# A change to a kernel

A Trainium2 kernel in raw Bass. Each change is traced through the code before it is run; then its result is given, and at the end why.

## The inputs

The reference program's inputs, by name, type and shape:

~~~text
x: float32 [100000, 128]
src: int32 [50000]
dst: int32 [50000]
edge_attr_16: float32 [50000, 16]
edge_weight: float32 [50000]
L0_gnn_Ws: float32 [3, 128, 128]
L0_gnn_bs: float32 [3, 128]
L0_gnn_gammas: float32 [3, 128]
L0_gnn_betas: float32 [3, 128]
L1_gnn_wpool1: float32 [128, 128]
L1_gnn_bpool1: float32 [128]
L1_gnn_wself1: float32 [128, 128]
L1_gnn_weve1: float32 [128, 128]
L1_gnn_wconv1: float32 [2]
L1_gnn_bconv1: float32 [1]
L1_gnn_bias1: float32 [128]
L1_gnn_wpool2: float32 [128, 128]
L1_gnn_bpool2: float32 [128]
L1_gnn_wself2: float32 [128, 128]
L1_gnn_weve2: float32 [128, 128]
L1_gnn_wconv2: float32 [2]
L1_gnn_bconv2: float32 [1]
L1_gnn_bias2: float32 [128]
L2_gnn_W1_l: float32 [128, 128]
L2_gnn_W1_r: float32 [128, 128]
L2_gnn_b1: float32 [128]
L2_gnn_W2_l: float32 [128, 128]
L2_gnn_W2_r: float32 [128, 128]
L2_gnn_b2: float32 [128]
L3_gnn_Wl: float32 [128, 128]
L3_gnn_bl: float32 [128]
L3_gnn_Wr: float32 [128, 128]
L3_gnn_br: float32 [128]
L3_gnn_We: float32 [16, 128]
L3_gnn_att: float32 [4, 32]
L3_gnn_bias: float32 [128]
L3_gnn_gamma: float32 [128]
L3_gnn_beta: float32 [128]
~~~

## The kernel

This version passes the check below. Parts that the changes do not touch are left out, as marked.

~~~python
from contextlib import ExitStack
import concourse.bass as bass
from concourse import mybir
F32 = mybir.dt.float32
I32 = mybir.dt.int32
U8 = mybir.dt.uint8
ALU = mybir.AluOpType
ACT = mybir.ActivationFunctionType
AX = mybir.AxisListType
P = 128
D = 128
T = 8
# ... lines 13 to 26 left out
        self.node_chunks = -(-n_nodes // CH)
        self.edge_chunks = -(-n_edges // CH)
# ... lines 29 to 38 left out
def used_before(c, lag):
    return not isinstance(c, int) or c >= lag
def sweep(eng, chunks, full, step, peeled=1):
# ... lines 42 to 66 left out
    def sb(self, name, shape, dt=F32):
        return self.stack.enter_context(self.nc.sbuf_tensor(f"{self.name}_{name}", shape, dt))
    def ps(self, name, shape):
        return self.stack.enter_context(self.nc.psum_tensor(f"{self.name}_{name}", shape, F32))
    def sem(self, name):
        s = self.nc.alloc_semaphore(f"{self.name}_{name}")
        self.sems.append(s)
        return s
# ... lines 75 to 82 left out
def rsqrt(dve, y, x, tmp, step, base):
    yi = y.bitcast(I32)
    dve.tensor_scalar(yi, x.bitcast(I32), 1, None, ALU.logical_shift_right).then_inc(step, 1)
# ... lines 86 to 95 left out
def load_constants(nc, a, k):
# ... lines 97 to 114 left out
    with Phase(nc, "const") as ph:
# ... lines 116 to 138 left out
        with nc.Block() as block:
# ... lines 140 to 145 left out
            def _(pool):
# ... lines 147 to 154 left out
                pool.affine_select(out=k["ident"][:, :], in_=k["ident"][:, :], compare_op=ALU.not_equal,
                                   fill=1.0, base=0, pattern=[[-1, P]], channel_multiplier=1).then_inc(ident_made, 1)
                pool.affine_select(out=k["flip"][:, :], in_=k["flip"][:, :], compare_op=ALU.not_equal,
                                   fill=1.0, base=1 - P, pattern=[[1, P]], channel_multiplier=1).then_inc(ident_made, 1)
# ... lines 159 to 205 left out
def edge_rows_load(eng, out, src, sh, lag, sem):
    whole, head = sh.e // P, sh.e % P
# ... lines 208 to 219 left out
def index_tables(nc, a, k, dram, sh):
# ... lines 221 to 223 left out
    with Phase(nc, "index") as ph:
# ... lines 225 to 255 left out
        with nc.Block() as block:
            @block.gpsimd
            def _(pool):
# ... lines 259 to 265 left out
                pool.memset(k["edge_idx"][:, sh.edge_chunks, :, :], 0).then_inc(filled, 1)
# ... lines 267 to 272 left out
            def _(sp):
# ... lines 274 to 282 left out
                sp.dma_start(dram["degree"].rearrange("(p c) o -> p (c o)", p=P), zero[:, :]).then_inc(zeroed, 16)
                whole = (groups - 1) * P * P
                for i, (rows, out) in enumerate(((dst_rows, dp[1:1 + sh.edges_padded]), (ew_rows, dram["edge_ew"]),
                                                 (mask_rows, dram["run_mask"][1:1 + sh.edges_padded]))):
                    sp.wait_ge(rows_out, i + 1)
                    sp.dma_start(out[0:whole].rearrange("(g t e) -> t g e", t=P, e=P), rows[:, 0:groups - 1, :]).then_inc(padded, 16)
# ... lines 289 to 296 left out
            def _(dve):
# ... lines 298 to 306 left out
                outs = {"dst": dst_tab[:, :], "same": same_tab[:, :], "ew": k["ew_tab"][:, :], "src": k["edge_idx"][:, 0:sh.edge_chunks, 0, :],
                        "place": k["edge_idx"][:, 0:sh.edge_chunks, 1, :], "near": k["dst_idx"][:, 0:sh.edge_tiles]}
# ... lines 309 to 376 left out
class RowNorm:
# ... lines 378 to 391 left out
    def take(self, dve, z, n, slot):
        for j in range(T):
            ins = dve.bn_stats(self.stats[0:n, slot + j, :], z[0:n, j, :])
        if slot + T == self.slots:
# ... lines 396 to 413 left out
    def take_root(self, act, turn, eps):
        act.wait_ge(self.var_ready, turn + 1)
        act.activation(self.rooted_var[:, :], self.tmp[:, 1, :], ACT.Sqrt, bias=eps[:, 0:1]).then_inc(self.rooted, 1)
# ... lines 417 to 423 left out
    def apply(self, act, out, z, n, slot):
        for j in range(T):
            at = slot + j
# ... lines 427 to 429 left out
class GatNodes:
    def __init__(self, ph, k, dram, sh, table, out):
        self.ph, self.k, self.sums_dram, self.sh, self.table, self.out = ph, k, dram["sums_gat"], sh, table, out
# ... lines 433 to 443 left out
    def load(self, sp, t, pair, scattered):
        ph, sh = self.ph, self.sh
        for b in range(2):
            sp.wait_ge(self.z1_done[b], t + 1)
            sp.sem_inc(ph.gate, 1)
        for s, n in enumerate(scattered):
            if not isinstance(n, int) or n > 0:
                sp.wait_ge(ph.scattered[s], 16 * T * n)
                sp.sem_inc(ph.gate, 1)
        for b in range(2):
            c = pair * 2 + b
            sp.dma_start(self.sums[b][0:sh.rows(c), :, :], node_rows(self.sums_dram, c, sh)).then_inc(self.sums_in[b], 16)
        for b in range(2):
            c = pair * 2 + b
            sp.wait_ge(self.z2_done[b], t + 1)
            sp.sem_inc(ph.gate, 1)
            sp.dma_start(self.x[b][0:sh.rows(c), :, :], node_rows(self.table, c, sh)).then_inc(self.x_in[b], 16)
# ... lines 461 to 478 left out
    def store_past(self, act, t, past):
        for b in range(2):
            act.wait_ge(self.out_ready[b], t + 1)
            act.sem_inc(self.ph.gate, 1)
# ... lines 483 to 489 left out
    def scalar(self, act, t, pair, past):
        rows, past_rows = self.pair_rows(pair), self.pair_rows(past)
        self.gelu(act, t, rows)
        self.root2(act, t)
        self.norm2(act, t, past_rows)
        self.root1(act, t)
        self.norm1(act, t, rows, 0)
        self.store_past(act, t, past)
        self.norm1(act, t, rows, 1)
    def scalar_end(self, act, t, past):
# ... lines 500 to 502 left out
        for b in range(2):
            act.wait_ge(self.stored[b], 16 * t + 32)
            act.sem_inc(self.ph.gate, 1)
# ... lines 506 to 550 left out
    def vector(self, dve, t, pair, past):
        rows = self.pair_rows(pair)
        self.last_norm(dve, t, self.pair_rows(past)[1])
        self.add_x(dve, t, rows)
        self.end_norm(dve, t)
        self.first_norm(dve, t, rows)
        self.add_beta(dve, t, rows)
        self.end_first_norm(dve, t)
        self.scale_add(dve, t, rows, 0)
        self.take_second(dve, t, rows)
        self.scale_add(dve, t, rows, 1)
class Norm:
    def __init__(self, ph, name, slots, newton=False, copies=1):
# ... lines 564 to 569 left out
        self.step = ph.sem(f"{name}_step")
# ... lines 571 to 574 left out
    def take(self, dve, z, n, slot):
        for j in range(T):
            ins = dve.bn_stats(self.stats[0:n, slot + j, :], z[0:n, j, :])
# ... lines 578 to 608 left out
    def take_root(self, act, turn, eps):
        act.wait_ge(self.var_ready, turn + 1)
        act.activation(self.root[:, :], self.tmp[:, 1, :], ACT.Sqrt, bias=eps[:, 0:1], scale=1.0 / D).then_inc(self.rooted, 1)
    def apply(self, act, out, z, n, slot, copy=0):
        for j in range(T):
            at = slot + j
# ... lines 615 to 617 left out
class NodePhase(Phase):
    def __init__(self, nc, name, sh, streams, out):
        super().__init__(nc, name)
        self.sh, self.streams, self.out_dram = sh, streams, out
    def __enter__(self):
# ... lines 623 to 625 left out
        self.gate = self.sem("gate")
        self.out_ready = self.sem("out_ready")
        return self
    def load_program(self, sp, free):
        def step(c, b, q):
            n = self.sh.rows(c)
            for name, src in self.streams.items():
                if used_before(c, 2):
                    for sem, per in free[name]:
                        sp.wait_ge(sem, per * (c - 1))
                        sp.sem_inc(self.gate, 1)
                sp.dma_start(self.buf[name][b][0:n, :, :], node_rows(src, c, self.sh)).then_inc(self.landed[name][b], 16)
        self.node_sweep(sp, step)
    def node_sweep(self, eng, step):
        sweep(eng, self.sh.node_chunks, self.sh.node_chunks - 1, step)
    def have(self, eng, name, b, q):
        eng.wait_ge(self.landed[name][b], 16 * q + 16)
def norm_nodes(nc, k, dram, sh, name, table, x0, out, scale_row, shift_row):
    pairs = sh.node_pairs
    with NodePhase(nc, name, sh, {"y": table, "x0": x0}, out) as ph:
# ... lines 646 to 651 left out
        def pair_units(eng, unit):
            unit(0, 0)
            unit(1, 1)
            with eng.Fori(1, pairs // 2) as q:
# ... lines 656 to 664 left out
        with nc.Block() as block:
# ... lines 666 to 669 left out
            def _(pe):
                def unit(m, par):
                    for c, b, i, n in chunks(m, par):
                        if not isinstance(m, int) or m >= 2:
# ... lines 674 to 688 left out
            def _(dve):
# ... lines 690 to 696 left out
                def unit(m, par):
                    for c, b, i, n in chunks(m, par):
                        ph.have(dve, "y", b, m)
                        if not isinstance(m, int) or m >= 2:
# ... lines 701 to 703 left out
                    if not isinstance(m, int) or m >= 1:
# ... lines 705 to 708 left out
            def _(act):
                def unit(m, par):
                    ln.take_root(act, m, k["ln_eps"])
                    act.wait_ge(ln.ready, m + 1)
                    for c, b, i, n in chunks(m, par):
                        if not isinstance(m, int) or m >= 2:
# ... lines 715 to 726 left out
def merged_sweep(eng, k, sh, edge_unit, node_unit, first_behind=2):
    full, last = sh.edge_pairs, sh.node_pairs - 1
    def ready(j):
        at = slice(j, j + 1) if isinstance(j, int) else bass.ds(j, 1)
        return eng.value_load(k["ready"][0:1, at], min_val=0, max_val=last)
    def nodes(first, end, scattered):
        with eng.If(first < end):
            with eng.Fori(first, end) as m:
                node_unit(m, scattered)
        with eng.Else():
            pass
    def slot_counts(par, q):
# ... lines 739 to 745 stand in the diff
    for q in range(2):
        unit(0, q)
        unit(1, q)
# ... lines 749 to 758 stand in the diff
    nodes(ready(full), last, all_slots)
    node_unit(last, all_slots)
def fused_sweep(eng, k, sh, unit, turn=None):
    full, turns, last = sh.edge_pairs, sh.turns, sh.node_pairs - 1
    def slot_counts(par, q):
        return [q, q, q, q] if par else [q, q, q - 1, q - 1]
    def step(par, q, halves=4, back=4):
        j = 2 * q + par
        fused = not isinstance(j, int) or j >= 3
        unit(j, par, q, halves, back, 2 * j - 6 if fused else None, slot_counts(*before(par, q)))
    step(0, 0, back=0)
# ... lines 770 to 772 left out
    with eng.Fori(2, full // 2) as q:
        step(0, q)
        step(1, q)
    step(0, full // 2, halves=2)
    step(1, full // 2, halves=0, back=2)
    if turn is None:
        return
    all_slots = [(sh.edge_chunks + 3 - b) // 4 for b in range(4)]
# ... lines 781 to 783 left out
    with eng.If(turns + 2 < end):
        with eng.Fori(turns + 2, end) as t:
# ... lines 786 to 790 left out
def pair_at(eng, k, sh, t):
    at = slice(t, t + 1) if isinstance(t, int) else bass.ds(t, 1)
    return eng.value_load(k["turn_pair"][0:1, at], min_val=0, max_val=sh.node_pairs - 2)
def wait_from(eng, sem, n):
    if not isinstance(n, int) or n > 0:
        eng.wait_ge(sem, n)
class Conv(Phase):
    def __init__(self, nc, name, k, dram, sh, table, sums, out, streams, turn_banks, out_banks, fill=None, wide=D):
        super().__init__(nc, name)
        self.fill_table, self.fill_row = fill if fill else (None, None)
        self.wide = wide
        self.k, self.dram, self.sh, self.table, self.out_dram, self.streams = k, dram, sh, table, out, streams
        self.node_sums, self.turn_banks, self.out_banks = sums, turn_banks, out_banks
    def __enter__(self):
# ... lines 805 to 807 left out
        self.idx = [self.sb(f"idx{b}", [P, 2 * T], I32) for b in range(8)]
        self.result = [self.sb(f"result{b}", [P, T, D]) for b in range(4)]
        self.gate = self.sem("gate")
        self.slots = self.sem("slots")
        self.gathered = [self.sem(f"gathered{b}") for b in range(4)]
        self.scattered = [self.sem(f"scattered{b}") for b in range(4)]
# ... lines 814 to 830 left out
        for sem, n in semaphores:
# ... lines 832 to 834 left out
    def pool_program(self, pool):
        sh, k = self.sh, self.k
        nodes_end = pool.to_reg(sh.n - 1)
        def copy_indices(c, s):
            pool.tensor_copy(self.idx[s][:, :], k["edge_idx"][:, bass.ds(c, 1), :, :].rearrange("p o a t -> p (o a t)")).then_inc(self.slots, 1)
        def gather(c, s):
            b = s % 4
            if used_before(c, 4):
                pool.wait_ge(self.e_turned, 2 * c - 6)
                pool.sem_inc(self.gate, 1)
                if self.wide > D:
                    pool.wait_ge(self.src_taken, c - 3)
                    pool.sem_inc(self.gate, 1)
            pool.wait_ge(self.slots, c + 1)
            pool.sem_inc(self.gate, 1)
            for t in range(T):
                pool.indirect_dma_start(self.rows[b][:, t, :], None, self.table[:, :],
                                        bass.IndirectOffsetOnAxis(self.idx[s][:, t:t + 1], 0)).then_inc(self.gathered[b], 16)
        def scatter(c, s):
            b = s % 4
            pool.wait_ge(self.e_out_read, 2 * c + 2)
            pool.sem_inc(self.gate, 1)
            for t in range(T):
                pool.indirect_dma_start(self.node_sums[:, :], bass.IndirectOffsetOnAxis(self.idx[s][:, T + t:T + t + 1], 0),
                                        self.result[b][:, t, :], None, bounds_check=nodes_end,
                                        oob_is_err=False).then_inc(self.scattered[b], 16)
        def step(q, s):
            c = 8 * q + s
            if not isinstance(c, int) or c + 2 < sh.edge_chunks:
                if used_before(c, 6):
                    pool.wait_ge(self.scattered[(s + 2) % 4], (2 * q + ((s - 6) // 4 + 1)) * (16 * T))
                    pool.sem_inc(self.gate, 1)
                copy_indices(c + 2, (s + 2) % 8)
            gather(c, s)
            if s % 2:
                for back in (5, 4):
                    if used_before(c, back):
                        scatter(c - back, (s - back) % 8)
        copy_indices(0, 0)
        copy_indices(1, 1)
        whole = (sh.edge_chunks - 1) // 8
        for s in range(8):
            step(0, s)
        with pool.Fori(1, whole) as q:
            for s in range(8):
                step(q, s)
        for c in range(8 * whole, sh.edge_chunks):
            step(c // 8, c % 8)
        for c in range(sh.edge_chunks - 5, sh.edge_chunks):
            scatter(c, c % 8)
        for b in range(4):
            pool.wait_ge(self.scattered[b], 16 * T * ((sh.edge_chunks + 3 - b) // 4))
# ... lines 887 to 906 left out
    def result_free(self, eng, par, q, i):
        if i % 2 == 0 and (not isinstance(q, int) or q >= 1):
            eng.wait_ge(self.scattered[2 * par + i // 2], 16 * T * q)
    def load_nodes(self, sp, m, scattered):
        for name in sorted(self.streams, key=lambda name: name == "sums"):
            for b in range(2):
                c = m * 2 + b
                if name == "y":
                    sp.wait_ge(self.nodes_turned, 2 * m + b + 1)
                    sp.sem_inc(self.gate, 1)
                if name in self.used:
                    sp.wait_ge(self.used[name], 2 * m + b + 1)
                    sp.sem_inc(self.gate, 1)
                if name == "sums" and b == 0:
                    for s, n in enumerate(scattered):
                        if not isinstance(n, int) or n > 0:
                            sp.wait_ge(self.scattered[s], 16 * T * n)
                            sp.sem_inc(self.gate, 1)
# ... lines 925 to 932 left out
    def all_filled(self, sp):
        if self.fill_table is not None:
            sp.wait_ge(self.filled, 16 * self.sh.node_chunks)
# ... lines 936 to 983 left out
    def store_before(self, act, m, out):
        act.wait_ge(self.finished, 2 * m + 2)
        act.sem_inc(self.gate, 1)
        if isinstance(m, int):
# ... lines 988 to 1005 left out
def scan_start(eng, done, states, g, i):
    if isinstance(g, int) and g == 0:
# ... lines 1008 to 1010 left out
class GcnEdges:
    def __init__(self, ph, weight, bias, scale_shift):
        self.ph, self.weight, self.bias, self.scale_shift = ph, weight, bias, scale_shift
# ... lines 1014 to 1027 left out
    def sync(self, sp, j, par, q, halves, back):
        for b in range(halves // 2):
            if not isinstance(j, int) or j >= 1:
                sp.wait_ge(self.weighted, 4 * j + 2 * b - 2)
                sp.sem_inc(self.ph.gate, 1)
            sp.dma_start(self.w_all[b][:, :], self.weights[bass.ds(j * (2 * CH) + b * CH, CH)].partition_broadcast(P)).then_inc(self.w_in[b], 16)
    def tensor(self, pe, j, par, q, halves, back):
# ... lines 1035 to 1040 left out
        if halves == 0 and self.scale_shift is None:
            pe.wait_ge(self.summed, 2 * self.ph.sh.edge_chunks)
# ... lines 1043 to 1048 left out
    def take_src_dinv(self, act, j, par, q, halves):
        for b in range(halves // 2):
            act.wait_ge(self.ph.gathered[2 * par + b], 16 * T * q + 16 * T)
            act.activation(self.src_dinv[:, bass.ds(j * (2 * T) + b * T, T)], self.ph.rows[2 * par + b][:, :, D], ACT.Copy).then_inc(self.ph.src_taken, 1)
    def sync_end(self, sp):
        if self.scale_shift is not None:
            return
        whole, end = (self.groups - 1) * P * P, self.ph.sh.edges_padded
        out = self.ph.dram["edge_w"]
        sp.wait_ge(self.w_in_rows, 1)
        sp.dma_start(out[0:whole].rearrange("(g t e) -> t g e", t=P, e=P), self.w_rows[:, 0:self.groups - 1, :]).then_inc(self.w_out, 16)
        sp.dma_start(out[whole:end].rearrange("(t e) -> t e", e=P), self.w_rows[0:self.tail, self.groups - 1, :]).then_inc(self.w_out, 16)
        sp.wait_ge(self.w_out, 32)
    def make_weights(self, dve):
        dve.wait_ge(self.ph.src_taken, self.ph.sh.edge_chunks)
# ... lines 1064 to 1069 left out
    def scalar(self, act, j, par, q, halves, back):
        ph, ss = self.ph, self.scale_shift
        if ss is None:
            self.take_src_dinv(act, j, par, q, halves)
            return
        for i in range(halves):
            g = 4 * j + i
            bank = ph.e_turn[i % ph.turn_banks]
            act.wait_ge(ph.e_turned, g + 1)
            act.activation(bank[:, :], bank[:, :], ACT.Identity, bias=ss[:, 1:2], scale=ss[:, 0:1]).then_inc(ph.e_turn_read, 1)
    def weigh(self, dve, j, i):
        ph, g = self.ph, 4 * j + i
# ... lines 1082 to 1087 left out
    def vector(self, dve, j, par, q, halves, back):
        ph = self.ph
        making = halves == 0 and self.scale_shift is None
        if making:
            self.make_weights(dve)
        if back:
            wait_from(dve, ph.e_out_read, 4 * j - 4)
            dve.tensor_copy(self.scales[:, 0:back * H], ph.k["dinv_slot"][:, bass.ds((j - 1) * (2 * T), back * H)]).then_inc(self.scales_set, 1)
        for i in range(4):
            g = 4 * j + i
            if i < halves:
                self.weigh(dve, j, i)
            if i < back:
                dve.wait_ge(ph.e_multiplied, g - 3)
                dve.wait_ge(self.scales_set, j)
                result_of_tiles(dve, ph, par, q, i, self.scales, self.bias)
            if i < halves:
                dve.wait_ge(self.weighted, g + 1)
                start = scan_start(dve, self.summed, self.sums, g, i)
                dve.tensor_tensor_scan(self.sums[:, i, :], ph.k["same_run"][:, bass.ds(j * (4 * HALF) + i * HALF, HALF)],
                                       ph.e_turn[i % ph.turn_banks][:, :], start, ALU.mult, ALU.add).then_inc(self.summed, 1)
        if making:
            self.weights_to_rows(dve)
def result_of_tiles(dve, ph, par, q, i, scales, bias):
    par, q = before(par, q)
# ... lines 1113 to 1117 left out
class EveEdges:
    def __init__(self, ph, no):
        k = ph.k
        self.ph = ph
# ... lines 1122 to 1129 left out
    def sync(self, sp, j, par, q, halves, back):
        pass
# ... lines 1132 to 1134 left out
        ph = self.ph
# ... lines 1136 to 1170 left out
    def scalar(self, act, j, par, q, halves, back):
        ph = self.ph
# ... lines 1173 to 1182 left out
        def begin(i):
            g = 4 * j + i
            wait_from(act, self.lo_done, g - 1)
            act.sem_inc(ph.gate, 1)
            act.activation(self.begin[:, i % 2, :], ph.k["same_run"][:, bass.ds(j * (4 * HALF) + i * HALF, HALF)], ACT.Copy,
# ... lines 1188 to 1202 left out
    def vector(self, dve, j, par, q, halves, back):
        ph = self.ph
# ... lines 1205 to 1213 left out
        def scans(i):
# ... lines 1215 to 1218 left out
            dve.tensor_tensor_scan(self.hi[:, i % 2, :], ph.k["same_run"][:, bass.ds(j * (4 * HALF) + i * HALF, HALF)], self.bank[i % 2][:, :],
# ... lines 1220 to 1229 left out
class SageEdges:
    def __init__(self, ph, weight, bias):
        self.ph, self.weight, self.bias = ph, weight, bias
# ... lines 1233 to 1235 left out
    def sync(self, sp, j, par, q, halves, back):
        pass
# ... lines 1238 to 1246 left out
    def scalar(self, act, j, par, q, halves, back):
        pass
    def vector(self, dve, j, par, q, halves, back):
        ph = self.ph
        if back:
            wait_from(dve, ph.e_out_read, 4 * j - 4)
            dve.tensor_copy(self.scales[:, 0:back * H], ph.k["inv_count"][:, bass.ds((j - 1) * (2 * T), back * H)]).then_inc(self.scales_set, 1)
        for i in range(4):
            g = 4 * j + i
            if i < back:
                dve.wait_ge(ph.e_multiplied, g - 3)
                dve.wait_ge(self.scales_set, j)
                result_of_tiles(dve, ph, par, q, i, self.scales, self.bias)
            if i < halves:
                dve.wait_ge(ph.e_turned, g + 1)
                start = scan_start(dve, self.summed, self.sums, g, i)
                dve.tensor_tensor_scan(self.sums[:, i, :], ph.k["same_run"][:, bass.ds(j * (4 * HALF) + i * HALF, HALF)],
                                       ph.e_turn[i % ph.turn_banks][:, :], start, ALU.mult, ALU.add).then_inc(self.summed, 1)
class GcnNodes:
    def __init__(self, ph, no, scale_shift, next_scale_shift, as_rows):
        self.ph, self.no, self.scale_shift, self.next_ss, self.as_rows = ph, no, scale_shift, next_scale_shift, as_rows
# ... lines 1268 to 1289 left out
        ph = self.ph
# ... lines 1291 to 1299 left out
    def tensor_end(self, pe):
        last = self.ph.sh.node_chunks - 2
# ... lines 1302 to 1307 left out
    def scalar(self, act, m, scattered):
        ph = self.ph
        ph.turned_to_sbuf(act, m, self.scale_shift)
        self.finish_scalar(act, m)
    def finish_scalar(self, act, m):
        ph = self.ph
# ... lines 1314 to 1322 left out
    def vector(self, dve, m, scattered):
        ph, k = self.ph, self.ph.k
        dve.wait_ge(ph.n_out_read, 4 * m + 4)
        for b in range(2):
            n = ph.sh.rows(m * 2 + b)
            column = bass.ds((ph.sh.node_chunks - 1) - m * 2 - b, 1)
# ... lines 1329 to 1357 left out
    def vector_end(self, dve):
        ph, k, sh = self.ph, self.ph.k, self.ph.sh
        gamma, beta = k[f"gamma{self.no}"], k[f"beta{self.no}"]
        mean, sq, var, m2, root = (self.small[:, i:i + 1] for i in range(5))
        ss, step, gram = self.next_ss, self.bn_step, self.gram
        dve.wait_ge(self.gram_done, sh.node_chunks + 3)
# ... lines 1364 to 1380 left out
        if self.last:
# ... lines 1382 to 1385 left out
            dve.wait_ge(self.gram_done, sh.node_chunks + 5)
# ... lines 1387 to 1391 left out
        self.ph, self.weight, self.finish = ph, weight, finish
# ... lines 1393 to 1401 left out
        self.ph.multiply_nodes(pe, m, self.weight, add="x0" if self.finish == "norm" else None)
# ... lines 1403 to 1411 left out
    def vector(self, dve, m, scattered):
        ph = self.ph
        norm = self.finish == "norm"
        self.finish_vector(dve, m)
        for i in range(4):
            b = i // 2
            n = ph.sh.rows(m * 2 + b)
            half = slice(H * (i % 2), H * (i % 2) + H)
            ph.multiplied_node(dve, m, i)
            if i % 2 == 0:
                ph.have(dve, "sums", m, b)
                dve.wait_ge(ph.finished, 2 * m + b + 1)
            dve.tensor_tensor(self.z[b][0:n, half, :], ph.node_out(i, n), ph.buf["sums"][b][0:n, half, :], ALU.add).then_inc(ph.n_out_read, 1)
            if i % 2:
                ph.read_node(dve, m, i)
                dve.sem_inc(ph.used["sums"], 1)
                if norm:
                    ins = self.ln.take(dve, self.z[b], n, b * T)
                else:
                    dve.sem_inc(self.z_done, 1)
        if norm:
            ins.then_inc(self.ln.step, 1)
            dve.wait_ge(self.ln.ready, m + 1)
            self.ln.solve_var(dve, m + 1)
# ... lines 1436 to 1440 left out
    def scalar(self, act, m, scattered):
        self.ph.turned_to_sbuf(act, m)
        self.finish_scalar(act, m)
    def finish_scalar(self, act, m):
        ph = self.ph
# ... lines 1446 to 1457 left out
def run_conv(nc, ph, edges, nodes):
    k, sh = ph.k, ph.sh
    with nc.Block() as block:
# ... lines 1461 to 1465 left out
        def _(sp):
            merged_sweep(sp, k, sh, lambda *u: edges.sync(sp, *u), lambda *u: ph.load_nodes(sp, *u))
# ... lines 1468 to 1470 left out
        def _(pe):
            nodes.tensor_start(pe)
            merged_sweep(pe, k, sh, lambda *u: edges.tensor(pe, *u), lambda *u: nodes.tensor(pe, *u))
            nodes.tensor_end(pe)
        @block.scalar
        def _(act):
            merged_sweep(act, k, sh, lambda *u: edges.scalar(act, *u), lambda *u: nodes.scalar(act, *u))
# ... lines 1478 to 1480 left out
        def _(dve):
            nodes.vector_start(dve)
            merged_sweep(dve, k, sh, lambda *u: edges.vector(dve, *u), lambda *u: nodes.vector(dve, *u))
            nodes.finish_vector(dve, sh.node_pairs)
            nodes.vector_end(dve)
def gcn_conv(nc, k, dram, sh, name, no, table, x0, out, scale_shift, next_scale_shift, as_rows=None, fill=None):
# ... lines 1487 to 1491 left out
    with Conv(nc, name, k, dram, sh, gathered, sums, out, streams, turn_banks=2, out_banks=1, fill=fill, wide=wide) as ph:
        run_conv(nc, ph, GcnEdges(ph, k[f"gcn{no}"], k[f"gcn_b{no}"], scale_shift),
                 GcnNodes(ph, no, scale_shift, next_scale_shift, as_rows))
def eve_conv(nc, k, dram, sh, name, no, table, out, finish, x0=None, fill=None):
    sums = dram["sums_eve%d" % no]
    streams = {"y": table, "sums": sums} | ({"x0": x0} if x0 is not None else {})
    with Conv(nc, name, k, dram, sh, table, sums, out, streams, turn_banks=1, out_banks=1, fill=fill) as ph:
        run_conv(nc, ph, EveEdges(ph, no), LinearNodes(ph, k[f"self{no}"], finish))
def sage_conv(nc, k, dram, sh, name, no, table, out, finish, x0=None, fill=None):
    sums = dram["sums_sage%d" % no]
    streams = {"y": table, "sums": sums} | ({"x0": x0} if x0 is not None else {})
    with Conv(nc, name, k, dram, sh, table, sums, out, streams, turn_banks=2, out_banks=2, fill=fill) as ph:
        run_conv(nc, ph, SageEdges(ph, k[f"sage_l{no}"], k[f"sage_b{no}"]), LinearNodes(ph, k[f"sage_r{no}"], finish))
class Degrees(Phase):
    def __init__(self, nc, k, dram, sh, x, out, fill):
        super().__init__(nc, "deg")
        self.k, self.dram, self.sh, self.x_dram, self.out_dram = k, dram, sh, x, out
        self.fill_table, self.fill_row = fill
    def __enter__(self):
        super().__enter__()
        tiles = self.sh.edge_tiles
        self.pairs = [self.sb(f"pairs{b}", [2, 2 * CH]) for b in range(2)]
# ... lines 1514 to 1521 stand in the diff
        self.deg, self.lift, self.pos, self.root, self.inv, self.dinv = (
            self.sb(n, [P, 2, T]) for n in ("deg", "lift", "pos", "root", "inv", "dinv"))
        self.gate = self.sem("gate")
# ... lines 1525 to 1531 stand in the diff
        self.deg_read, self.lifted, self.rooted = self.sem("deg_read"), self.sem("lifted"), self.sem("rooted")
        self.inverted, self.dinv_ready = self.sem("inverted"), self.sem("dinv_ready")
        self.low_scaled, self.high_scaled = self.pair("low_scaled"), self.pair("high_scaled")
        self.filled = self.sem("filled")
        return self
    def grant(self, pool):
        pool.sem_inc(self.deg_read, 1)
        for b in range(2):
            pool.sem_inc(self.low_scaled[b], 1)
            pool.sem_inc(self.high_scaled[b], 1)
            pool.sem_inc(self.stored[b], 16)
# ... lines 1543 to 1575 stand in the diff
        n = halves * HALF
        if n == 0:
            return
        if used_before(j, 2):
            sp.wait_ge(self.summed, 2 * j - 2)
            sp.sem_inc(self.gate, 1)
        sp.dma_start(self.k["same_run"][:, bass.ds(j * (2 * CH), n)],
                     self.dram["run_mask"][bass.ds(j * (2 * CH), n)].partition_broadcast(P)).then_inc(self.mask_in[par], 16)
        sp.dma_start(self.pairs[par][0:1, 0:n], self.dram["edge_ew"][bass.ds(j * (2 * CH), n)].partition_broadcast(1)).then_inc(self.ew_in[par], 16)
    def load(self, sp, m, scattered):
        sh = self.sh
        for s, n in enumerate(scattered):
            if not isinstance(n, int) or n > 0:
                sp.wait_ge(self.scattered[s], 16 * T * n)
                sp.sem_inc(self.gate, 1)
        sp.wait_ge(self.deg_read, m + 1)
        sp.sem_inc(self.gate, 1)
        for b in range(2):
            c = m * 2 + b
            sp.dma_start(self.deg[0:sh.rows(c), b, :].unsqueeze(2), node_rows(self.dram["degree"], c, sh)).then_inc(self.deg_in[b], 16)
        for b in range(2):
            c = m * 2 + b
            sp.wait_ge(self.low_scaled[b], m + 1)
            sp.sem_inc(self.gate, 1)
            sp.wait_ge(self.high_scaled[b], m + 1)
            sp.sem_inc(self.gate, 1)
            sp.dma_start(self.x[b][0:sh.rows(c), :, :], node_rows(self.x_dram, c, sh)).then_inc(self.x_in[b], 16)
    def tensor(self, pe, j, par, q, halves, back):
        for i in range(halves // 2):
            c = 2 * j + i
            pe.wait_ge(self.summed, c + 1)
            pe.sem_inc(self.gate, 1)
            if used_before(c, 2):
                pe.wait_ge(self.counts_ready, c - 1)
                pe.sem_inc(self.gate, 1)
            for t in range(T):
                mm = pe.transpose(self.sums_bank[i][:, t, :], self.sums[i][:, t * P:(t + 1) * P], self.k["ident"][0:2, 0:2])
            mm.then_inc(self.turned, 1)
    def scan(self, dve, j, par, q, i):
# ... lines 1615 to 1618 left out
        if used_before(c, 1):
            dve.wait_ge(self.summed, c)
        if used_before(c, 2):
            dve.wait_ge(self.turned, c - 1)
        start = self.sums[1 - i][:, CH - 1:CH] if used_before(c, 1) else 0.0
# ... lines 1624 to 1634 stand in the diff
            dve.memset(self.pairs[b][:, :], 1.0).then_inc(self.constants_set, 1)
        for b in range(2):
            dve.memset(self.xs[b][:, :, :], 0.0).then_inc(self.constants_set, 1)
    def vector(self, dve, j, par, q, halves, back):
        for i in range(2):
            if i < back // 2:
                self.take_sums(dve, j - 1, *before(par, q), i)
            if i < halves // 2:
                self.scan(dve, j, par, q, i)
        if halves == 0:
            self.edge_factors(dve)
    def edge_factors(self, dve):
        k, deg = self.k, self.both_tab[:, :, 0]
        dve.wait_ge(self.counts_ready, self.sh.edge_chunks)
        dve.tensor_scalar(self.e_lift[:, :], deg, 1.0, 1e-12, ALU.add, ALU.max).then_inc(self.e_lifted, 1)
        dve.tensor_scalar(self.e_pos[:, :], deg, 1.0, 0.0, ALU.add, ALU.is_gt).then_inc(self.e_step, 1)
        dve.reciprocal(k["inv_count"][:, :], self.both_tab[:, :, 1]).then_inc(self.e_step, 1)
        dve.wait_ge(self.e_rooted, 1)
# ... lines 1653 to 1662 stand in the diff
        act.activation(self.root[:, :, :], self.lift[:, :, :], ACT.Sqrt).then_inc(self.rooted, 1)
        act.wait_ge(self.dinv_ready, m + 1)
        for b in range(2):
            n = sh.rows(m * 2 + b)
            act.wait_ge(self.x_in[b], 16 * m + 16)
            act.wait_ge(self.stored[b], 16 * m + 16)
            for t in range(LOW):
                ins = act.activation(self.xs[b][0:n, t, 0:D], self.x[b][0:n, t, :], ACT.Copy, scale=self.dinv[0:n, b, t:t + 1])
            ins.then_inc(self.low_scaled[b], 1)
        for b in range(2):
            c = m * 2 + b
            act.wait_ge(self.low_scaled[b], m + 2)
            act.sem_inc(self.gate, 1)
# ... lines 1676 to 1685 stand in the diff
            dve.wait_ge(self.deg_in[b], 16 * m + 16)
        dve.tensor_scalar(self.lift[:, :, :], self.deg[:, :, :], 1.0, 1e-12, ALU.add, ALU.max).then_inc(self.lifted, 1)
        dve.tensor_scalar(self.pos[:, :, :], self.deg[:, :, :], 1.0, 0.0, ALU.add, ALU.is_gt).then_inc(self.deg_read, 1)
        dve.wait_ge(self.rooted, m + 1)
        dve.reciprocal(self.inv[:, :, :], self.root[:, :, :]).then_inc(self.inverted, 1)
        for b in range(2):
            dve.wait_ge(self.low_scaled[b], m + 1)
        dve.wait_ge(self.inverted, m + 1)
        dve.wait_ge(self.deg_read, m + 2)
        dve.tensor_tensor(self.dinv[:, :, :], self.inv[:, :, :], self.pos[:, :, :], ALU.mult).then_inc(self.dinv_ready, 1)
        dve.wait_ge(self.dinv_ready, m + 1)
        for b in range(2):
            n = sh.rows(m * 2 + b)
            dve.wait_ge(self.x_in[b], 16 * m + 16)
            dve.wait_ge(self.stored[b], 16 * m + 16)
            dve.tensor_copy(self.xs[b][0:n, :, D], self.dinv[0:n, b, :])
            dve.tensor_tensor(self.xs[b][0:n, LOW:T, 0:D], self.x[b][0:n, LOW:T, :],
                              spread_features(self.dinv[0:n, b, LOW:T], [n, T - LOW, D]), ALU.mult).then_inc(self.high_scaled[b], 1)
        for b in range(2):
            column = bass.ds((sh.node_chunks - 1) - m * 2 - b, 1)
            dve.tensor_tensor(k["dinv_sq"][:, column, :].rearrange("p o t -> p (o t)"), self.dinv[:, b, :], self.dinv[:, b, :], ALU.mult)
def degrees(nc, k, dram, sh, x, out, fill):
    with Degrees(nc, k, dram, sh, x, out, fill) as ph:
        with nc.Block() as block:
            @block.gpsimd
            def _(pool):
                ph.grant(pool)
                ph.pool_program(pool)
# ... lines 1714 to 1727 stand in the diff
            @block.vector
# ... lines 1729 to 1735 stand in the diff
        super().__init__(nc, name)
        self.k, self.sh, self.table, self.attr_dram = k, sh, table, a["edge_attr_16"]
        self.node_sums = dram["sums_gat"]
        self.heads, self.width = a["L3_gnn_att"].shape
        self.n_attr = self.attr_dram.shape[1]
        self.real = sh.e - (sh.edge_chunks - 1) * CH
    def __enter__(self):
# ... lines 1743 to 1745 left out
        self.idx = [self.sb(f"idx{b}", [P, 3 * T], I32) for b in range(8)]
# ... lines 1747 to 1760 left out
        self.gate, self.slots = self.sem("gate"), self.sem("slots")
        self.gathered = [self.sem(f"gathered{b}") for b in range(4)]
        self.scattered = [self.sem(f"scattered{b}") for b in range(4)]
# ... lines 1764 to 1779 left out
    def pool_program(self, pool):
        sh, k = self.sh, self.k
        nodes_end = pool.to_reg(sh.n - 1)
        dst_idx = k["dst_idx"][:, :].rearrange("p (c t) -> p c t", t=T)
        def copy_indices(c, s):
            pool.tensor_copy(self.idx[s][:, 0:2 * T], k["edge_idx"][:, bass.ds(c, 1), :, :].rearrange("p o a t -> p (o a t)")).then_inc(self.slots, 1)
            pool.tensor_copy(self.idx[s][:, 2 * T:3 * T], dst_idx[:, bass.ds(c, 1), :].rearrange("p o t -> p (o t)")).then_inc(self.slots, 1)
        def gather(c, s):
            b = s % 4
            if used_before(c, 4):
                pool.wait_ge(self.turned, 2 * c - 6)
                pool.sem_inc(self.gate, 1)
            pool.wait_ge(self.slots, 2 * c + 2)
            pool.sem_inc(self.gate, 1)
            for t in range(T):
                for rows, at in ((self.src_rows, t), (self.dst_rows, 2 * T + t)):
                    pool.indirect_dma_start(rows[b][:, t, :], None, self.table[:, :],
                                            bass.IndirectOffsetOnAxis(self.idx[s][:, at:at + 1], 0)).then_inc(self.gathered[b], 16)
        def scatter(c, s):
            b = s % 4
            pool.wait_ge(self.result_ready, 2 * c + 2)
            pool.sem_inc(self.gate, 1)
            for t in range(T):
                pool.indirect_dma_start(self.node_sums[:, :], bass.IndirectOffsetOnAxis(self.idx[s][:, T + t:T + t + 1], 0),
                                        self.result[b][:, t, :], None, bounds_check=nodes_end,
                                        oob_is_err=False).then_inc(self.scattered[b], 16)
        def step(q, s):
            c = 8 * q + s
            if not isinstance(c, int) or c + 2 < sh.edge_chunks:
                if used_before(c, 6):
                    pool.wait_ge(self.scattered[(s + 2) % 4], (2 * q + ((s - 6) // 4 + 1)) * (16 * T))
                    pool.sem_inc(self.gate, 1)
                copy_indices(c + 2, (s + 2) % 8)
            gather(c, s)
            if used_before(c, 4):
                scatter(c - 4, (s + 4) % 8)
        copy_indices(0, 0)
        copy_indices(1, 1)
        whole = (sh.edge_chunks - 1) // 8
        for s in range(8):
            step(0, s)
        with pool.Fori(1, whole) as q:
            for s in range(8):
                step(q, s)
        for c in range(8 * whole, sh.edge_chunks):
            step(c // 8, c % 8)
        for c in range(sh.edge_chunks - 4, sh.edge_chunks):
            scatter(c, c % 8)
        for b in range(4):
            pool.wait_ge(self.scattered[b], 16 * T * ((sh.edge_chunks + 3 - b) // 4))
    def sync(self, sp, nodes, j, par, q, halves, back, t, scattered):
        self.load_attr(sp, j, halves)
        if t is None:
            return
        for b in range(2):
            nodes.load(sp, t + b, pair_at(sp, self.k, self.sh, t + b), scattered)
    def load_attr(self, sp, j, halves):
        sh, ea = self.sh, self.attr_dram
        for b in range(halves // 2):
            c = 2 * j + b
            if not isinstance(j, int) or j >= 1:
                sp.wait_ge(self.turned, 4 * j + 2 * b - 2)
                sp.sem_inc(self.gate, 1)
            if isinstance(c, int) and c == sh.edge_chunks - 1:
                whole, left = self.real // P, self.real % P
                sp.dma_start(self.attr[b][:, T - whole:T, :], ea[left:self.real, :].rearrange("(t p) d -> p t d", p=P)).then_inc(self.attr_in[b], 16)
                sp.dma_start(self.attr[b][P - left:P, T - whole - 1, :], ea[0:left, :]).then_inc(self.attr_in[b], 16)
            else:
                part = ea[bass.ds((sh.e - CH) - c * CH, CH), :]
                sp.dma_start(self.attr[b][:, :, :], part.rearrange("(t p) d -> p t d", p=P)).then_inc(self.attr_in[b], 16)
    def tensor(self, pe, j, par, q, halves, back, t, scattered):
        k = self.k
        def turn(i):
            if i >= halves:
                return
            slot, g = 2 * par + i // 2, 4 * j + i
            wait_from(pe, self.copied, 2 * g)
            if i % 2 == 0:
                last = isinstance(j, int) and 2 * j + i // 2 == self.sh.edge_chunks - 1
                pe.wait_ge(self.gathered[slot], 32 * T * q + 32 * T)
                pe.wait_ge(self.attr_in[i // 2], 16 * j + 16 + (16 if last else 0))
                wait_from(pe, self.attr_copied, 2 * j + i // 2)
            for n, t in enumerate(tiles_of(i % 2)):
                pe.transpose(self.src_ps[:, n * P:(n + 1) * P], self.src_rows[slot][:, t, :], k["ident"][:, :])
                mm = pe.transpose(self.dst_ps[:, n * P:(n + 1) * P], self.dst_rows[slot][:, t, :], k["ident"][:, :])
# ... lines 1865 to 1929 left out
    def scalar(self, act, nodes, j, par, q, halves, back, t, scattered):
# ... lines 1931 to 1959 left out
        def start(g, i):
            wait_from(act, self.diffs, g - 1)
            act.sem_inc(self.gate, 1)
            act.activation(self.begin[i % 2][:, :], k["same_run"][:, bass.ds((g - i) * HALF + i * HALF, HALF)], ACT.Copy,
# ... lines 1964 to 1984 left out
        if t is not None:
            nodes.norm1(act, t, rows, 0)
            past = None if isinstance(t, int) and t == 0 else pair_at(act, k, self.sh, t - 1)
# ... lines 1988 to 2014 left out
    def vector(self, dve, nodes, j, par, q, halves, back, t, scattered):
# ... lines 2016 to 2036 left out
        def sums(i):
# ... lines 2038 to 2040 left out
            go_on = (lambda z: 0.0 if isinstance(g, int) and g == 0 else z[1 - s][:, HALF - 1:HALF])
# ... lines 2042 to 2054 left out
        def divide(i):
# ... lines 2056 to 2059 left out
            slot = 2 * p + i // 2
# ... lines 2061 to 2067 left out
            if i % 2 == 0 and (not isinstance(n, int) or n >= 1):
                dve.wait_ge(self.scattered[slot], 16 * T * n)
            dve.tensor_tensor(self.result[slot][:, H * (i % 2):H * (i % 2) + H, :].rearrange("p t (a w) -> p (t a) w", w=self.width),
# ... lines 2071 to 2113 left out
def gat_conv(nc, a, k, dram, sh, name, table, out):
    with GatConv(nc, name, a, k, dram, sh, table) as ph:
        nodes = GatNodes(ph, k, dram, sh, table, out)
        with nc.Block() as block:
            @block.gpsimd
            def _(pool):
                nodes.grant(pool)
                pool.memset(ph.attr[(sh.edge_chunks - 1) % 2][:, :, :], 0.0).then_inc(ph.attr_set, 1)
                ph.pool_program(pool)
            @block.sync
            def _(sp):
                sp.wait_ge(ph.attr_set, 1)
                fused_sweep(sp, k, sh, lambda *u: ph.sync(sp, nodes, *u),
                            lambda t, pair, past, scattered: nodes.load(sp, t, pair, scattered))
# ... lines 2128 to 2143 left out
def build(nc, a, out):
    sh = Shapes(a["x"].shape[0], a["src"].shape[0])
    nodes_padded = sh.node_chunks * CH
# ... lines 2147 to 2150 left out
    dram = {f"sums_{n}": scratch(f"sums_{n}", [sh.n, D]).ap() for n in bias_of} | {
            "degree": scratch("degree", [nodes_padded, 1]).ap(),
            "scaled_rows": scratch("scaled_rows", [sh.n, WIDE]).ap(),
            "run_mask": scratch("run_mask", [sh.edges_padded + 1], U8).ap(),
            "dst_padded": scratch("dst_padded", [sh.edges_padded + 1], I32).ap(),
# ... lines 2156 to 2158 left out
    with ExitStack() as ctx:
# ... lines 2160 to 2192 left out
        def fill(n):
            return dram[f"sums_{n}"], k[bias_of[n]]
# ... lines 2195 to 2222 left out
~~~

## The check

Each version is built for the chip and then run in the instruction-level simulator with its race detector on. The run must end, and the outputs must be finite and agree with the reference within bounds. A version can fail by a data race, a semaphore race, a deadlock, NaN or inf, wrong values, a read of memory that it has not written, or a refusal by the build. The simulator fills memory that was never written with NaN and refuses most reads of bytes that still belong to an earlier tile.

## Change 1, to the kernel above

~~~diff
--- before.py
+++ after.py
@@ -739,7 +739,8 @@
         return [q, q, q, q] if par else [q, q, q - 1, q - 1]
     def unit(par, q):
         j = 2 * q + par
-        edge_unit(j, par, q, 4, 4 if not isinstance(j, int) or j else 0)
+        if edge_unit:
+            edge_unit(j, par, q, 4, 4 if not isinstance(j, int) or j else 0)
         if not isinstance(j, int) or j >= first_behind:
             if node_unit:
                 nodes(ready(j - 1 if not isinstance(j, int) or j > first_behind else 1), ready(j), slot_counts(par, q))
@@ -749,10 +750,12 @@
     with eng.Fori(2, full // 2) as q:
         unit(0, q)
         unit(1, q)
-    edge_unit(full, 0, full // 2, 2, 4)
+    if edge_unit:
+        edge_unit(full, 0, full // 2, 2, 4)
     if node_unit:
         nodes(ready(full - 1), ready(full), slot_counts(0, full // 2))
-    edge_unit(full + 1, 1, full // 2, 0, 2)
+    if edge_unit:
+        edge_unit(full + 1, 1, full // 2, 0, 2)
     if not node_unit:
         return
     all_slots = [(sh.edge_chunks + 3 - b) // 4 for b in range(4)]
@@ -1514,8 +1517,6 @@
         self.sums = [self.sb(f"sums{b}", [2, CH]) for b in range(2)]
         self.both_tab = self.sb("both_tab", [P, tiles, 2])
         self.e_lift, self.e_pos, self.e_root, self.e_inv = (self.sb(n, [P, tiles]) for n in ("e_lift", "e_pos", "e_root", "e_inv"))
-        self.deg_slot = [self.sb(f"deg_slot{b}", [P, T]) for b in range(4)]
-        self.place_slot = [self.sb(f"place_slot{b}", [P, T], I32) for b in range(8)]
         self.sums_bank = [self.ps(f"sums_bank{b}", [P, T, 2]) for b in range(2)]
         self.x = [self.sb(f"x{b}", [P, T, D]) for b in range(2)]
         self.xs = [self.sb(f"xs{b}", [P, T, WIDE]) for b in range(2)]
@@ -1525,7 +1526,7 @@
         self.constants_set = self.sem("constants_set")
         self.mask_in, self.ew_in = self.pair("mask_in"), self.pair("ew_in")
         self.summed, self.turned = self.sem("summed"), self.sem("turned")
-        self.deg_ready, self.counts_ready, self.place_set = self.sem("deg_ready"), self.sem("counts_ready"), self.sem("place_set")
+        self.counts_ready = self.sem("counts_ready")
         self.scattered = [self.sem(f"scattered{b}") for b in range(4)]
         self.e_lifted, self.e_rooted, self.e_step = self.sem("e_lifted"), self.sem("e_rooted"), self.sem("e_step")
         self.x_in, self.deg_in, self.stored = self.pair("x_in"), self.pair("deg_in"), self.pair("stored")
@@ -1543,33 +1544,13 @@
     def pool_program(self, pool):
         sh, k = self.sh, self.k
         nodes_end = pool.to_reg(sh.n - 1)
-        def copy_places(c, s):
-            pool.tensor_copy(self.place_slot[s][:, :], k["edge_idx"][:, bass.ds(c, 1), 1, :].rearrange("p o t -> p (o t)")).then_inc(self.place_set, 1)
-        def step(q, s):
-            c, b = 8 * q + s, s % 4
-            if not isinstance(c, int) or c + 2 < sh.edge_chunks:
-                if used_before(c, 6):
-                    pool.wait_ge(self.scattered[(s + 2) % 4], (2 * q + ((s - 6) // 4 + 1)) * (16 * T))
-                    pool.sem_inc(self.gate, 1)
-                copy_places(c + 2, (s + 2) % 8)
-            pool.wait_ge(self.place_set, c + 1)
-            pool.sem_inc(self.gate, 1)
-            pool.wait_ge(self.deg_ready, c + 1)
+        for c in range(sh.edge_chunks):
+            pool.wait_ge(self.counts_ready, c + 1)
             pool.sem_inc(self.gate, 1)
             for t in range(T):
-                pool.indirect_dma_start(self.dram["degree"][:, :], bass.IndirectOffsetOnAxis(self.place_slot[s][:, t:t + 1], 0),
-                                        self.deg_slot[b][:, t:t + 1], None, bounds_check=nodes_end,
-                                        oob_is_err=False).then_inc(self.scattered[b], 16)
-        copy_places(0, 0)
-        copy_places(1, 1)
-        whole = (sh.edge_chunks - 1) // 8
-        for s in range(8):
-            step(0, s)
-        with pool.Fori(1, whole) as q:
-            for s in range(8):
-                step(q, s)
-        for c in range(8 * whole, sh.edge_chunks):
-            step(c // 8, c % 8)
+                pool.indirect_dma_start(self.dram["degree"][:, :], bass.IndirectOffsetOnAxis(k["edge_idx"][:, c, 1, t:t + 1], 0),
+                                        self.both_tab[:, c * T + t, 0:1], None, bounds_check=nodes_end,
+                                        oob_is_err=False).then_inc(self.scattered[c % 4], 16)
         for b in range(4):
             pool.wait_ge(self.scattered[b], 16 * T * ((sh.edge_chunks + 3 - b) // 4))
     def sync(self, sp, j, par, q, halves, back):
@@ -1624,11 +1605,8 @@
         dve.tensor_tensor_scan(self.sums[i][:, :], self.k["same_run"][0:2, bass.ds(c * CH, CH)],
                                self.pairs[par][:, i * CH:(i + 1) * CH], start, ALU.mult, ALU.add).then_inc(self.summed, 1)
     def take_sums(self, dve, j, par, q, i):
-        c, slot = 2 * j + i, 2 * par + i
+        c = 2 * j + i
         dve.wait_ge(self.turned, c + 1)
-        if not isinstance(q, int) or q >= 1:
-            dve.wait_ge(self.scattered[slot], 16 * T * q)
-        dve.tensor_copy(self.deg_slot[slot][:, :], self.sums_bank[i][:, :, 0]).then_inc(self.deg_ready, 1)
         dve.tensor_copy(self.both_tab[:, bass.ds(c * T, T), :], self.sums_bank[i][:, :, :]).then_inc(self.counts_ready, 1)
     def vector_start(self, dve):
         for b in range(2):
@@ -1653,10 +1631,9 @@
         dve.reciprocal(self.e_inv[:, :], self.e_root[:, :]).then_inc(self.e_step, 1)
         dve.wait_ge(self.e_step, 3)
         dve.tensor_tensor(k["dinv_slot"][:, :], self.e_inv[:, :], self.e_pos[:, :], ALU.mult).then_inc(self.e_step, 1)
-    def scalar(self, act, j, par, q, halves, back):
-        if halves == 0:
-            act.wait_ge(self.e_lifted, 1)
-            act.activation(self.e_root[:, :], self.e_lift[:, :], ACT.Sqrt).then_inc(self.e_rooted, 1)
+    def edge_root(self, act):
+        act.wait_ge(self.e_lifted, 1)
+        act.activation(self.e_root[:, :], self.e_lift[:, :], ACT.Sqrt).then_inc(self.e_rooted, 1)
     def node_scalar(self, act, m, scattered):
         sh = self.sh
         act.wait_ge(self.lifted, m + 1)
@@ -1676,10 +1653,14 @@
             act.wait_ge(self.high_scaled[b], m + 2)
             act.sem_inc(self.gate, 1)
             act.dma_start(node_rows(self.out_dram, c, sh), self.xs[b][0:sh.rows(c), :, :]).then_inc(self.stored[b], 16)
-        for b in range(2):
-            c = m * 2 + b
+    def fill_program(self, act):
+        sh = self.sh
+        def fill(c):
             n = sh.rows(c)
             act.dma_start(node_rows(self.fill_table, c, sh), spread_slots(self.fill_row[0:n, :], [n, T, D])).then_inc(self.filled, 16)
+        with act.Fori(0, sh.node_chunks - 1) as c:
+            fill(c)
+        fill(sh.node_chunks - 1)
     def node_vector(self, dve, m, scattered):
         sh, k = self.sh, self.k
         for b in range(2):
@@ -1714,14 +1695,17 @@
             @block.sync
             def _(sp):
                 sp.wait_ge(ph.constants_set, 4)
-                merged_sweep(sp, k, sh, lambda *u: ph.sync(sp, *u), lambda *u: ph.load(sp, *u), first_behind=3)
+                merged_sweep(sp, k, sh, lambda *u: ph.sync(sp, *u), None)
+                merged_sweep(sp, k, sh, None, lambda *u: ph.load(sp, *u))
             @block.tensor
             def _(pe):
                 merged_sweep(pe, k, sh, lambda *u: ph.tensor(pe, *u), None)
             @block.scalar
             def _(act):
                 act.wait_ge(ph.constants_set, 4)
-                merged_sweep(act, k, sh, lambda *u: ph.scalar(act, *u), lambda *u: ph.node_scalar(act, *u), first_behind=3)
+                ph.fill_program(act)
+                ph.edge_root(act)
+                merged_sweep(act, k, sh, None, lambda *u: ph.node_scalar(act, *u))
                 for b in range(2):
                     act.wait_ge(ph.stored[b], 16 * sh.node_pairs + 16)
                 act.wait_ge(ph.filled, 16 * sh.node_chunks)
@@ -1729,7 +1713,8 @@
             def _(dve):
                 ph.vector_start(dve)
                 dve.wait_ge(ph.constants_set, 4)
-                merged_sweep(dve, k, sh, lambda *u: ph.vector(dve, *u), lambda *u: ph.node_vector(dve, *u), first_behind=3)
+                merged_sweep(dve, k, sh, lambda *u: ph.vector(dve, *u), None)
+                merged_sweep(dve, k, sh, None, lambda *u: ph.node_vector(dve, *u))
                 dve.wait_ge(ph.e_step, 4)
 class GatConv(Phase):
     def __init__(self, nc, name, a, k, dram, sh, table):
~~~

### Trace

1. The diff, hunk by hunk.
- `merged_sweep`: `edge_unit` may be None; three calls get a guard.
- `Degrees.__enter__`: `deg_slot` (4 tiles), `place_slot` (8 tiles), `deg_ready` and `place_set` go.
- `pool_program`: an unrolled `for c in range(sh.edge_chunks)`. It waits on `counts_ready`, takes offsets from `k["edge_idx"]` and data from `both_tab`, and increments `scattered[c % 4]`.
- `take_sums`: the wait on `scattered[slot]` and the copy to `deg_slot` go.
- `scalar` becomes `edge_root`.
- The fill DMAs leave `node_scalar` for a new `fill_program` loop on `filled`.
- `degrees`: SP, ACT and DVE run the node sweep after the edge sweep, with `first_behind` 2 instead of 3.

2. Operand shapes. `both_tab` is `[P, tiles, 2]`, so `[:, c * T + t, 0:1]` is `[P, 1]`. `k["edge_idx"][:, c, 1, t:t + 1]` is also `[P, 1]`, in int32. Both indices are Python ints, so no register enters the access patterns. The old slot held the same 128 values for the same `t`. The printed lines show nothing illegal here.

3. Who writes those bytes first? `edge_idx` belongs to the index phase; Pool's `copy_places` already read it in this phase. `both_tab` for chunk c is written by the DVE copy that carries `.then_inc(self.counts_ready, 1)`, and Pool waits for `c + 1`. For c=0 it waits for 1, after the first copy. DVE copies complete in order, so count c+1 covers chunk c. Each chunk has its own T columns, never overwritten. `edge_factors` only reads the table. The source needs no wait for reuse.

4. PSUM reuse. `tensor` waits `counts_ready >= c - 1` before it rewrites bank i for c >= 2. For c=2 this is 1, reached when chunk 0 has been copied from the bank. The removed `deg_slot` copy was another read on the same engine before it. Nothing is lost.

5. Does the new program order deadlock? SP `sync` for j waits `summed >= 2j - 2` from DVE scans. Those scans need the masks, which SP sends in order. PE waits on `summed` and `counts_ready`. DVE ends its edge sweep in `edge_factors`, waiting for `e_rooted`; ACT issues the fills without a wait and then waits for `e_lifted`, which DVE increments before waiting on `e_rooted`. No edge-side wait depends on a node-side increment. The node sweeps then meet in one order on SP, ACT and DVE. No cycle appears.

6. Is `first_behind` 2 consistent? At j=2 the range is `ready(1)` to `ready(2)` with par 0, q=1, so counts `[1, 1, 0, 0]`, meaning chunks 0 and 1. At j=3 the counts are `[1, 1, 1, 1]`, chunks 0 to 3. At j=4, `[2, 2, 1, 1]`. The ranges abut, and all three engines use the same default. The tail takes `all_slots`. Node pairs are visited once each.

7. `fill_program`. The loop runs c = 0 to `node_chunks - 2`, then the int last chunk. That is `node_chunks` DMAs of 16, matching `act.wait_ge(ph.filled, 16 * sh.node_chunks)`. That wait asks for the full total, so completion order among the fills does not matter. The internals of `rows` and `node_rows` are left out; register chunks were already passed to both.

8. Waits removed with the blocks. Formerly `take_sums` ran `dve.wait_ge(self.scattered[slot], 16 * T * q)` before refilling `deg_slot[slot]` and incrementing `deg_ready`. Pool needed `deg_ready >= c + 1` before scattering chunk c. So chunk 4 (slot 0, q=1) could not issue until `scattered[0]` had reached 128, all of chunk 0. Besides the buffer, this chain kept only one chunk in flight per semaphore.

9. Now run slot 0. Chunk 0 issues T=8 indirect DMAs, 16 each, on `scattered[0]`: 128 in all. Pool continues with chunks 1, 2 and 3 on the other semaphores, then chunk 4 after `counts_ready >= 5`. Nothing in that path waits for any scatter. Chunk 4 adds another 128 to `scattered[0]`, and chunk 8 a third 128. Does anything else hold chunk 4 until chunk 0 has landed? Pool's only `scattered` wait comes after the last chunk. `take_sums` has lost its own. The `gate` increments are not waited on between them. Nothing does.

10. Who waits on a partial count? `Degrees.load` does: `sp.wait_ge(self.scattered[s], 16 * T * n)`. For units j=2 and j=3, n=1 on slot 0, so it waits for 128; at j=4 it waits for 256. With chunks 0 and 4 both outstanding, 128 can be made of chunk 0's early engine completions plus some of chunk 4's. The Trainium skill's page "DMA: Bandwidth & Descriptors" warns of exactly this: two DMAs in flight sharing a semaphore can let a wait for the earlier count pass before its data has landed.

11. Does sharing Pool's queue restore order? The same page says all 16 SDMA engines finish independently, and on SWDGE each posts its own +1. A fast engine may post for chunk 4 while a slow one still owes chunk 0. Queue order is therefore no closure.

12. Does timing hide it? SP loads only after its whole edge sweep, whose last mask load at j = full waits for `summed >= 2 * full - 2`. By then DVE has scanned most chunks. But `summed` says nothing about scatter completion, and Pool can lag. For the final unit `all_slots` demands the whole total, so those waits are sound. The intermediate ones are reached whenever `ready(j-1) < ready(j)`; the table's contents are left out, but with `nodes` called at every j some range before the tail is likely non-empty.

13. The consequence of passing early is that `sp.dma_start(self.deg[...], node_rows(self.dram["degree"], ...))` reads DRAM rows that chunk 0's scatter still writes. That would be a data race too, but its root and first sign is the ambiguous wait.

14. Weighing. Shapes, table reuse, fills, PSUM and program order close. The remaining fault is `scattered[c % 4]`, which overlapping chunks can now feed while SP waits for intermediate multiples of 128. The forecast is a semaphore race at the node loads; a data race on `degree` ranks second. A pass would need the checker to treat one queue's completions as ordered, or no node range before the tail.

Verdict before the run: it fails with a semaphore race (chance of passing: 25 in 100).

### Result

The version failed with a semaphore race.

~~~text
SemaphoreRace: SP (I-1028) waits for semaphore $109 deg_scattered0 >= 128, which can be met by Pool (I-452) (incremented it to 16), Pool (I-453) (incremented it to 32), Pool (I-454) (incremented it to 48), Pool (I-455) (incremented it to 64), Pool (I-456) (incremented it to 80), Pool (I-457) (incremented it to 96), Pool (I-458) (incremented it to 112), Pool (I-459) (incremented it to 128) and also by Pool (I-452) (incremented it to 16), Pool (I-453) (incremented it to 32), Pool (I-454) (incremented it to 48), Pool (I-455) (incremented it to 64), Pool (I-456) (incremented it to 80), Pool (I-457) (incremented it to 96), Pool (I-458) (incremented it to 112), Pool (I-459) (incremented it to 128), Pool (I-492) (incremented it to 144), Pool (I-493) (incremented it to 160), Pool (I-494) (incremented it to 176), Pool (I-495) (incremented it to 192), Pool (I-496) (incremented it to 208), Pool (I-
~~~

## Trying a fix

Steps 8 to 10 found it: SP's `>= 128` on `deg_scattered0` can count chunk 0 (I-452 to I-459) or chunk 4 (from I-492; the message is cut). Pool must wait for slot `c % 4`'s earlier chunks before scattering chunk c, which cures all four semaphores.

~~~diff
--- before.py
+++ after.py
@@ -1546,4 +1546,7 @@
         nodes_end = pool.to_reg(sh.n - 1)
         for c in range(sh.edge_chunks):
+            if c >= 4:
+                pool.wait_ge(self.scattered[c % 4], 16 * T * (c // 4))
+                pool.sem_inc(self.gate, 1)
             pool.wait_ge(self.counts_ready, c + 1)
             pool.sem_inc(self.gate, 1)
~~~

Chunk 4 now starts after `scattered[0]` reaches 128, chunk 8 after 256, and likewise on every slot, so later increments follow those counted by SP's partial waits. The waited counts need only earlier scatters, hence no cycle. No space is added. The remaining risk is a fault hidden behind the first, in the separated node sweep or in left-out lines such as the contents of `ready`; the printed counts match the other phases' defaults. Chance of passing: 86 in 100.

The patched version passed the check.

The run confirms that the patched version passes the check; it was not run on a chip. The patch cures the fault: SP's intermediate counts become unambiguous on all four `scattered` semaphores. It gives up having two chunks in flight on one semaphore, so at most four chunks' scatters overlap, but keeps the direct table sources, the unrolled loop and the separate node sweep.

## Why change 1 failed

The Trainium skill's "DMA: Bandwidth & Descriptors" gives the rule: two DMAs in flight on one semaphore make a count short of their total ambiguous. Before the change, the wait on `scattered[slot]` in `take_sums` came before chunk 4's `deg_ready`, so Pool could not issue that chunk early.

A run on the chip could also go wrong: the skill page says completions on 16 engines are independent, so SP could read `degree` rows before chunk 0 has fully landed. How often it would do so was not measured.

The trace in hindsight. Steps 8 to 10 decided it, and they hold. Step 8's list is incomplete: `pool.wait_ge(self.scattered[(s + 2) % 4], ...)` went too. At c = 6 it asked for 128 on `scattered[0]`, but that is after chunk 4, so the `take_sums` wait was the one that held chunk 4.

Step 12's "likely non-empty" was a guess about the left-out contents of `ready`; the wait that the message reports fits it. Step 6's "visited once each" also rests on that table. The data race ranked second in step 14 would have the same cause; the message does not report it, and the patched version passed the detector.

To carry over. When waits are removed from a path that leads to DMAs, here together with a staging buffer, list them and check whether one also kept successive DMAs on a shared semaphore from overlapping while any engine waits for an intermediate count.
